# A change to a kernel

A Trainium2 kernel in Tile for eight cores. Each change is traced through the code before it is run; then its result is given, and at the end why.

## The inputs

From the reference program:

~~~python
kernel_name = 'mk_flamingo_gated_d1_seqx_r2_bb7289'
~~~

The reference program's inputs, by name, type and shape, before any split over the cores:

~~~text
x: bfloat16 [8, 512, 2048]
ctx_4096: bfloat16 [8, 512, 2048]
g_xattn: bfloat16 [1]
g_ffn: bfloat16 [1]
L0_ffn_W_base: bfloat16 [2048, 2048]
L0_ffn_b_base: bfloat16 [2048]
L0_ffn_W_gate: bfloat16 [8, 2048]
L0_ffn_W_thr: bfloat16 [2048]
L0_ffn_b_thr: bfloat16 [1]
L0_ffn_A_w: bfloat16 [8, 16, 2048]
L0_ffn_B_w: bfloat16 [8, 2048, 16]
~~~

## The kernel

This version passes the check below. Parts that the changes do not touch are left out, as marked.

~~~python
import numpy as np
import ml_dtypes
import concourse.bass as bass
from concourse import mybir
from concourse.libnrt import CoreAddress, get_dma_mask_from_physical, logical_to_physical_core_id
BF = mybir.dt.bfloat16
F32 = mybir.dt.float32
ALU = mybir.AluOpType
ACT = mybir.ActivationFunctionType
AX = mybir.AxisListType
ALL = ("core_a", "core_b", "hbm")
L, D, H = 512, 2048, 256
NCH, CW = 8, 256
BLK = 4640
OFF_B = 4096
OFF_A = 4096 + 256
def input_shard_spec():
    return {
        "x": (ALL, None, None),
        "ctx_4096": (ALL, None, None),
        "L0_ffn_W_base": (ALL, None),
        "L0_ffn_W_gate": (None, ALL),
        "L0_ffn_W_thr": (ALL,),
        "L0_ffn_A_w": (None, None, ALL),
        "L0_ffn_B_w": (None, ALL, None),
    }
# ... lines 27 to 49 left out
    fw = np.concatenate([head[:128], head[128:], nodc[:128], nodc[128:], np.eye(128)], 1)
    gc = np.concatenate([gcr[:128], gcr[128:], gci[:128], gci[128:]], 1)
    gv = np.concatenate([g[:, :256] for g in (gr[:128], gr[128:], gi[:128], gi[128:])] + [tail[128:]], 1)
    return [np.ascontiguousarray(m.astype(ml_dtypes.bfloat16)) for m in (fw, gc, gv)]
class Buf:
    def __init__(self, tag, make, bufs):
        self.tag, self.make, self.bufs, self.tile = tag, make, bufs, None
    def __getitem__(self, idx):
        if self.tile is None:
            self.tile = self.make()
        return self.tile[idx]
class Op:
    __slots__ = ("eng", "dur", "fn", "touch", "succ", "npred", "prio", "est", "lat", "start", "at", "name")
class Planner:
    HOPS = {
# ... lines 65 to 69 left out
    def __init__(self):
        self.ops, self.last_w, self.last_r = [], {}, {}
        self.users, self.live = {}, {}
    def op(self, eng, dur, fn, r=(), w=(), hold=(), prio=0.0, at=0.0, lat=0.0, after=(), name=""):
        o = Op()
        o.eng, o.dur, o.fn, o.prio, o.at, o.lat, o.name = eng, dur, fn, prio, at, lat, name
        o.succ, o.npred, o.est, o.start = [], 0, at, None
        preds = {id(a): a for a in after}
        data = set()
        for k in r:
            for p in self.last_w.get(k, [])[-1:]:
                preds[id(p)] = p
                data.add(id(p))
        for k in w:
            for p in self.last_w.get(k, [])[-1:] + self.last_r.get(k, []):
                preds[id(p)] = p
        for p in preds.values():
            hop = self.HOPS.get((p.eng, eng), 0.1)
            p.succ.append((o, hop if id(p) in data or p.eng != eng else 0.0))
            o.npred += 1
        for k in r:
            self.last_r.setdefault(k, []).append(o)
        for k in w:
            self.last_w.setdefault(k, []).append(o)
            self.last_r[k] = []
        o.touch = [b for b in dict.fromkeys(list(r) + list(w) + list(hold)) if isinstance(b, Buf)]
        for b in o.touch:
            self.users[b] = self.users.get(b, 0) + 1
        self.ops.append(o)
        return o
    def plan(self, key=None):
        key = key or (lambda o: o.prio)
        users = dict(self.users)
# ... lines 103 to 119 left out
        left = len(self.ops)
        while left:
# ... lines 122 to 148 left out
            for b in o.touch:
                if b not in held:
                    free[b.tag].pop(0)
                    held.add(b)
            end = s + o.dur
            o.start = s
            clock[o.eng] = end
            for b in o.touch:
                users[b] -= 1
                last[b] = max(last.get(b, 0.0), end + o.lat)
                if not users[b]:
                    free[b.tag].append(last[b] + 0.15)
                    free[b.tag].sort()
            for p, hop in o.succ:
                est[p] = max(est[p], end + o.lat + hop)
                npred[p] -= 1
                if not npred[p]:
                    lst = ready[p.eng]
                    lst.append((key(p), num[p], p))
                    lst.sort()
            order.append(o)
            left -= 1
        return order, max(clock.values())
LOADS = "x0 x1 x2 x3 fw c0 gc c1 gv s0 s1 s2 w c2 c3 c4"
PERIOD = 12.8
OFFS = {
    "kfold": 13.47, "K": -5.32, "qfold": 4.65, "Q": 3.12, "PQ": 50.62, "V1": 58.26, "corr": 30.78, "top":
    33.03, "exp": 29.01, "top2": -29.66, "WT": 30.59, "W1": 39.9, "W0": 14.12, "PB": 56.26, "PA": 33.16, "PC":
    -13.13, "D": 34.89, "ev": 68.46, "x2T": 45.56, "cs": 16.52, "prep": 125.65, "ffn": 110.94, "dz": 63.04,
}
ENGS = {
    (kind, j): eng
    for kind, eng, chunks in (
        ("PA0", "DVE", (4, 5, 6)),
        ("PA0", "Pool", (0, 1, 2, 3, 7)),
        ("PA1", "DVE", (3, 4)),
        ("PA1", "Pool", (0, 1, 2, 5, 6, 7)),
        ("PA2", "DVE", (0, 2, 6)),
        ("PA2", "Pool", (1, 3, 4, 5, 7)),
        ("PA3", "DVE", (0, 1, 5, 7)),
        ("PA3", "Pool", (2, 3, 4, 6)),
        ("PA4", "ACT", (0, 5)),
        ("PA4", "DVE", (3, 6)),
        ("PA4", "Pool", (1, 2, 4, 7)),
        ("PB0", "DVE", (4, 5)),
        ("PB0", "Pool", (0, 1, 2, 3, 6, 7)),
        ("PB1", "DVE", (0, 3, 5, 6)),
        ("PB1", "Pool", (1, 2, 4, 7)),
        ("PB2", "DVE", (0, 2, 3, 5, 6, 7)),
        ("PB2", "Pool", (1, 4)),
        ("PB3", "DVE", (6,)),
        ("PB3", "Pool", (0, 1, 2, 3, 4, 5, 7)),
        ("PB4", "ACT", (6, 7)),
        ("PB4", "DVE", (0, 2, 3, 4, 5)),
        ("PB4", "Pool", (1,)),
        ("PC1", "DVE", (0, 1, 4, 7)),
        ("PC1", "Pool", (2, 3, 5, 6)),
        ("PC2", "DVE", (0, 1, 2, 5, 6, 7)),
        ("PC2", "Pool", (3, 4)),
        ("PC4", "ACT", (2, 5, 6, 7)),
        ("PC4", "DVE", (0, 4)),
        ("PC4", "Pool", (1, 3)),
        ("kfold+", "DVE", (1, 3, 5, 6, 7)),
        ("kfold+", "Pool", (0, 2, 4)),
        ("kfold-", "DVE", (0, 4, 5, 6, 7)),
        ("kfold-", "Pool", (1, 2, 3)),
        ("qfold-", "DVE", (0, 1, 5)),
        ("qfold-", "Pool", (2, 3, 4, 7)),
        ("z", "DVE", (1, 3, 4, 5, 6)),
        ("z", "Pool", (0, 2, 7)),
    )
    for j in chunks
}
COST = {
    ("DVE", 1024): 0.602, ("DVE", 512): 0.335, ("DVE", 256): 0.2,
    ("Pool", 1024): 2.07, ("Pool", 512): 1.105, ("Pool", 256): 0.625,
}
COPY = {"DVE": 0.2, "Pool": 0.55, "ACT": 0.55}
def kernel(tc, ins, outs):
    nc = tc.nc
    out = outs[0]
    with (
        tc.sbuf_pool(name="const", bufs=1) as cp,
        tc.sbuf_pool(name="side", bufs=1) as fs,
        tc.psum_pool(name="psum", bufs=1) as pp,
    ):
        pl, fin = build(tc, nc, ins, outs, cp, fs, pp)
        order, _ = pl.plan()
        eng = mybir.EngineType
        with tc.manual_schedule(engines={eng.PE, eng.Activation, eng.DVE, eng.Pool}):
            for o in order:
                o.fn()
        fin()
def build(tc, nc, ins, outs, cp, fs, pp):
    V, S, P, T = nc.vector, nc.scalar, nc.gpsimd, nc.tensor
# ... lines 244 to 249 left out
    recv = nc.dram_tensor("recv_rows", [8, L, D], BF)
    pl = Planner()
    op = pl.op
    work_cm = tc.sbuf_pool(name="work", bufs=1)
    wp = work_cm.__enter__()
    def buf(tag, shape, dtype, bufs, pool=None):
        return Buf(tag, lambda: (pool or wp).tile(shape, dtype, name=tag, bufs=bufs), bufs)
    cfw = cp.tile([128, 1024 + 256 + 128], BF, name="cfw")
    cgc = cp.tile([128, 2048], BF, name="cgc")
    cgv = cp.tile([128, 1024 + 512], BF, name="cgv")
    every = cp.tile([128, 8, BLK], BF, name="every")
    xt = [cp.tile([128, D], BF, name=f"xt_{t}") for t in range(4)]
    xn = cp.tile([128, NCH, 4, CW], BF, name="xn")
    blk = cp.tile([128, BLK], BF, name="blk")
    s1 = cp.tile([128, 4, NCH], F32, name="s1")
    s2 = cp.tile([128, 4, NCH], F32, name="s2")
    tg = cp.tile([128, 2], F32, name="tg")
    nbt = cp.tile([128, 1], F32, name="nbt")
    nhalf = cp.tile([128, 4], F32, name="nhalf")
    small = cp.tile([128, 4], BF, name="small")
    ones = cp.tile([128, 128], BF, name="ones")
    csa = cp.tile([128, 137], F32, name="csa")
    hwT = cp.tile([128, 4, 128], BF, name="hwT")
    identg = cp.tile([128, 128], F32, name="identg")
    st4 = cp.tile([128, 8, 4], F32, name="st4")
    wm = cp.tile([128, 2], F32, name="wm")
    state = {}
    state["prep"] = tc.sbuf_pool(name="prep", bufs=1)
    qp = state["prep"].__enter__()
    wsh = qp.tile([128, 2, D], BF, name="wsh")
    ash = qp.tile([128, 256], BF, name="ash")
    gsh = qp.tile([9, 256], BF, name="gsh")
    bsh = qp.tile([128, 2, 128], BF, name="bsh")
    class Odd:
        def tile(self, *a, **k):
            if "odd" not in state:
                state["prep"].__exit__(None, None, None)
                state["odd_cm"] = tc.sbuf_pool(name="odd", bufs=1, reuse_waits="tile")
                state["odd"] = state["odd_cm"].__enter__()
            return state["odd"].tile(*a, **k)
    odd = Odd()
    def fmat(lt, s):
        return cfw[:, lt * 512 + s * 128 : lt * 512 + s * 128 + 128]
    def fqmat(lt, s):
        return fmat(lt, s) if s else cfw[:, 1024 + lt * 128 : 1024 + lt * 128 + 128]
    def fvmat(lt, s):
        return cgv[:, 1024 + s * 128 : 1024 + s * 128 + 128] if lt else fmat(0, s)
    def gcorr(k):
        return cgc[:, k * 512 : k * 512 + 512]
    def gconv(k, lt):
        return cgv[:, k * 256 + lt * 128 : k * 256 + lt * 128 + 128]
    ident = cfw[:, 1280:1408]
# ... lines 302 to 304 left out
    NCX = 5
    cx = [buf("cx", [128, 4, CW], BF, NCX, fs) for _ in range(NCH)]
    bia = [buf("cx", [128, 1024], BF, NCX, fs) for _ in range(2)]
    def load(at, out_, in_, keys, prio=0.0):
        op("SP", 0.06, lambda: nc.sync.dma_start(out=out_(), in_=in_), w=keys, lat=2.0, at=at, prio=prio)
    loads = {
# ... lines 311 to 329 left out
    for i, n in enumerate(seq):
        dst, src, dur = loads[n]
        (nc.scalar if i in (1, 3, 5, 7) else nc.sync).dma_start(out=dst(), in_=src)
        clock += dur
        when[n] = clock + 0.95
    when["small"] = max(when["s0"], when["s1"], when["s2"])
    when["ab"] = max(when["a"], when["b7"])
    for name in ("fw", "gc", "gv", "small", "w", "ab"):
        op("DMA", 0.0, lambda: None, w=[name], at=when[name])
    for t in range(4):
        op("DMA", 0.0, lambda: None, w=[("x", t, j) for j in range(NCH)], at=when[f"x{t}"])
    for j in range(NCX):
        op("DMA", 0.0, lambda: None, w=[cx[j]], at=when[f"c{j}"])
    def pr(j, off):
        return PERIOD * j + OFFS.get(off, DEF[off])
    def which(kind, j, default):
        return ENGS.get((kind, j), default)
    EN = {"DVE": V, "Pool": P}
    DEF = {
        "kfold": 14.0, "K": 15.0, "qfold": 16.0, "Q": 17.0, "PQ": 18.0, "V1": 19.0, "corr": 20.0, "top": 21.0,
        "exp": 21.0, "top2": 22.0, "WT": 24.0, "W1": 26.0, "W0": 26.5, "PB": 28.0, "PA": 30.0, "PC": 31.0,
        "D": 36.0, "ev": 37.0, "x2T": 44.0, "cs": 40.0, "prep": 30.0, "ffn": 60.0, "dz": 27.0,
    }
    op("Pool", 0.3, lambda: P.memset(nhalf[:], -0.5), w=["nhalf"], prio=-10)
    op("Pool", 0.3, lambda: P.memset(ones[:], 1.0), w=["ones"], prio=-10)
    mv = [buf("mv", [128, 2], F32, 4) for _ in range(4)]
    rs = [buf("rs", [128, 1], F32, 4) for _ in range(4)]
    for t in range(4):
        xk = [("x", t, j) for j in range(NCH)]
        if t != 1:
            st = buf("st", [128, 4, 6], F32, 2)
            for q in range(4):
                op("DVE", 0.61, lambda t=t, q=q, st=st: V.bn_stats(out=st[:, q, :], in_=xt[t][:, q * 512 : (q + 1) * 512]),
                   r=xk, w=[st], prio=-5 + t)
            def f(t=t, st=st):
                V.bn_aggr(out=mv[t][:], in_=st[:].rearrange("p a b -> p (a b)"))
                V.tensor_scalar(out=rs[t][:], in0=mv[t][:, 1:2], scalar1=1e-5, scalar2=None, op0=ALU.add)
            op("DVE", 0.3, f, r=[st], w=[mv[t], rs[t]], prio=-5 + t)
        else:
            ac = buf("ac", [128, 2], F32, 2)
            nm2 = buf("nm2", [128, 1], F32, 2)
            def f(t=t, ac=ac):
                S.activation(out=blk[:, 0:D], in_=xt[t][:], func=ACT.Copy, accum_out=ac[:, 0:1])
            op("ACT", 1.9, f, r=xk, w=[ac, "junk"], prio=-5 + t)
            def f(t=t, ac=ac, nm2=nm2):
                V.tensor_scalar(out=mv[t][:, 0:1], in0=ac[:, 0:1], scalar1=1.0 / D, scalar2=None, op0=ALU.mult)
                V.tensor_scalar(out=nm2[:], in0=mv[t][:, 0:1], scalar1=-1.0, scalar2=None, op0=ALU.mult)
            op("DVE", 0.14, f, r=[ac], w=[mv[t], nm2], prio=-6)
            def f(t=t, ac=ac, nm2=nm2):
                S.activation(out=blk[:, 0:D], in_=xt[t][:], func=ACT.Square, bias=nm2[:], accum_out=ac[:, 1:2])
            op("ACT", 1.9, f, r=xk + [nm2], w=[ac, "junk"], prio=-5 + t)
            def f(t=t, ac=ac):
                V.tensor_scalar(out=rs[t][:], in0=ac[:, 1:2], scalar1=1.0 / D, scalar2=1e-5, op0=ALU.mult, op1=ALU.add)
            op("DVE", 0.07, f, r=[ac], w=[rs[t]], prio=-6)
        def f(t=t):
            P.tensor_tensor(out=rs[t][:], in0=rs[t][:], in1=nhalf[:, 0:1], op=ALU.pow)
        op("Pool", 0.6, f, r=[rs[t], "nhalf"], w=[rs[t]], prio=-5)
        def f(t=t):
            V.tensor_scalar(
                out=xn[:, :, t, :], in0=xt[t][:].rearrange("p (j c) -> p j c", j=NCH),
                scalar1=mv[t][:, 0:1], scalar2=rs[t][:], op0=ALU.subtract, op1=ALU.mult,
            )
        op("DVE", 0.723, f, r=xk + [mv[t], rs[t]], w=[("xn", t, j) for j in range(NCH)], prio=-4)
    def f():
        S.activation(out=tg[:], in_=small[:, 0:2], func=ACT.Tanh)
    op("ACT", 0.2, f, r=["small"], w=["tg"], prio=0)
    op("DVE", 0.1, lambda: V.tensor_scalar(out=nbt[:], in0=small[:, 2:3], scalar1=0.5, scalar2=None, op0=ALU.mult),
       r=["small"], w=["nbt"], prio=0)
    op("DVE", 0.22, lambda: V.tensor_scalar(out=identg[:], in0=ident, scalar1=tg[:, 0:1], scalar2=None, op0=ALU.mult),
       r=["tg", "fw"], w=["identg"], prio=0)
    for o in range(2):
        def f(o=o):
            S.activation(out=blk[:, 0:D], in_=wsh[:, o, :], func=ACT.Copy, scale=1.0 / D, accum_out=wm[:, o : o + 1])
        op("ACT", 1.9, f, r=["w"], w=["junk", ("wm", o)], prio=pr(0, "prep"))
        def f(o=o):
            V.tensor_scalar(out=wsh[:, o, :], in0=wsh[:, o, :], scalar1=wm[:, o : o + 1], scalar2=None, op0=ALU.subtract)
# ... lines 406 to 409 left out
        def f(q=q, pt=pt):
            for k in range(4):
                for o in range(2):
                    T.transpose(
                        pt[:, k * 256 + o * 128 : k * 256 + o * 128 + 128],
                        wsh[:, o, (4 * q + k) * 128 : (4 * q + k) * 128 + 128],
                        ident,
                    )
        last_prep.append(op("PE", 0.6, f, r=["fw", ("wc", 0), ("wc", 1)], w=[pt], prio=pr(0, "prep")))
        def f(q=q, pt=pt):
            S.copy(out=blk[:, q * 1024 : (q + 1) * 1024], in_=pt[:])
        op("ACT", 0.9, f, r=[pt], w=["junk", ("blk", q)], prio=pr(0, "prep"))
    pt = buf("fw", [128, 1024], BF, 3, pp)
    def f(pt=pt):
        for o in range(2):
            T.transpose(pt[:, o * 128 : o * 128 + 128], bsh[:, o, :], ident)
            T.transpose(pt[:, 256 + o * 256 : 256 + o * 256 + 128], ash[:, o * 128 : o * 128 + 128], ident)
            T.transpose(
                pt[:, 256 + o * 256 + 128 : 256 + o * 256 + 137], gsh[:, o * 128 : o * 128 + 128], ident[0:9, 0:9]
            )
    last_prep.append(op("PE", 0.5, f, r=["fw", "ab"], w=[pt], prio=pr(0, "prep")))
    def f(pt=pt):
        S.copy(out=blk[:, OFF_B : OFF_B + 256], in_=pt[:, 0:256])
        S.copy(
            out=blk[:, OFF_A : OFF_A + 274].rearrange("p (a b) -> p a b", a=2),
            in_=pt[:, 256:768].rearrange("p (a b) -> p a b", a=2)[:, :, 0:137],
        )
    op("ACT", 0.8, f, r=[pt], w=[("blk", 4)], prio=pr(0, "prep"))
    op("DVE", 0.1, lambda: V.memset(blk[:, OFF_A + 274 : BLK], 0.0), w=[("blk", 5)], prio=-3)
    def f():
        with tc.collective(replica_groups=[list(range(8))], shared_outs=[every[:]], sems=1) as cc:
            inc = cc.remote_dma_broadcast_einops(every[:], blk[:], remote_sem=cc.sems[0], repeat="R p f -> S p R f")
            cc.wait_inc(cc.sems[0], inc, acquire=[every[:]])
    op("Pool", 1.0, f, r=[("blk", q) for q in range(6)], w=["every"], prio=-3, lat=32.0)
    def forward(j, tag, mats, rhs, r, bufs, kind):
        o = buf(tag, [128, 4, CW], BF, bufs)
        last = None
        for h in range(2):
            ps = buf("fw", [128, 2, CW], F32, 3, pp)
            def f(h=h, ps=ps):
                for i in range(2):
                    for lt in range(2):
                        T.matmul(ps[:, i, :], mats(lt, 2 * h + i), rhs(lt, 2 * h + i), start=lt == 0, stop=lt == 1)
            last = op("PE", 0.56, f, r=r + ["fw"], w=[ps], hold=[o], prio=pr(j, kind))
            op("ACT", 0.48, lambda h=h, ps=ps: S.copy(out=o[:, 2 * h : 2 * h + 2, :], in_=ps[:]),
               r=[ps], w=[o], prio=pr(j, kind))
        return o, last
    def product(j, X, Y, tag, kind, dflt, bufs, pool=None):
        e1, e2, e3, e4, e5 = (which(kind + str(i), j, dflt[i]) for i in range(5))
        t1 = buf("t1" + e1[0], [128, 4, CW], BF, 2 if e1 == "DVE" else 1)
        o = buf(tag, [128, 4, CW], BF, bufs, pool)
        p = pr(j, kind)
        op(e1, COST[e1, 1024], lambda: EN[e1].tensor_tensor(out=t1[:], in0=X[:], in1=Y[:], op=ALU.mult),
           r=[X, Y], w=[t1], hold=[o], prio=p)
        for a, b, e in ((0, 2, e2), (2, 0, e3)):
            op(e, COST[e, 512],
               lambda a=a, b=b, e=EN[e]: e.tensor_tensor(
                   out=o[:, a : a + 2, :], in0=X[:, a : a + 2, :], in1=Y[:, b : b + 2, :], op=ALU.mult),
               r=[X, Y], w=[o], prio=p)
        op(e4, COST[e4, 512],
           lambda: EN[e4].tensor_tensor(out=o[:, 2:4, :], in0=o[:, 2:4, :], in1=o[:, 0:2, :], op=ALU.subtract),
           r=[o], w=[o], prio=p)
        op(e4, COST[e4, 512],
           lambda: EN[e4].tensor_tensor(out=o[:, 0:2, :], in0=t1[:, 0:2, :], in1=t1[:, 2:4, :], op=ALU.add),
           r=[t1], w=[o], prio=p)
        if e5:
            def f():
                dst, src = o[0:1, 0:4:2, :], t1[0:1, 0:4:2, :]
                S.copy(out=dst, in_=src) if e5 == "ACT" else EN[e5].tensor_copy(out=dst, in_=src)
            op(e5, COPY[e5], f, r=[t1], w=[o], prio=p)
        return o
    last_w0 = None
    for j in range(NCH):
        c0 = j * CW
        if j >= NCX:
            load(24.0, lambda j=j: cx[j][:], ctx_v[:, :, c0 : c0 + CW], [cx[j]], prio=j)
        vrow = buf("vrow", [1, CW], BF, 2)
        load(20.0, lambda vrow=vrow: vrow[:], ctx_d[0, 511:512, c0 : c0 + CW], [vrow], prio=j)
        def fold(tag, src, r, kind, bufs):
            o = buf(tag, [128, 4, CW], BF, bufs)
            for i, alu in enumerate((ALU.add, ALU.subtract)):
                e = which(kind + "+-"[i], j, "DVE")
                op(e, COST[e, 512],
                   lambda i=i, alu=alu, e=EN[e]: e.tensor_tensor(
                       out=o[:, 2 * i : 2 * i + 2, :], in0=src()[:, 0:2, :], in1=src()[:, 2:4, :], op=alu),
                   r=r, w=[o], prio=pr(j, kind))
            return o
        kab = fold("kab", lambda j=j: cx[j], [cx[j]], "kfold", 2)
        K, _ = forward(j, "K", fmat, lambda lt, s, a=kab: a[:, 2 * (s % 2) + lt, :], [kab], 4, "K")
        xnk = [("xn", t, j) for t in range(4)]
        qab = fold("qab", lambda j=j: xn[:, j], xnk, "qfold", 1)
        Q, _ = forward(j, "Q", fqmat, lambda lt, s, a=qab: a[:, 2 * (s % 2) + lt, :], [qab], 2, "Q")
        PQ = product(j, Q, K, "PQ", "PQ", ["DVE"] * 4 + [None], 2)
        V1, _ = forward(j, "V1", fvmat, lambda lt, s, j=j: cx[j][:, 2 + lt, :], [cx[j], "gv"], 4, "V1")
        WT = buf("WT", [128, 4, CW], BF, 2)
        for b in range(2):
            cb = b * 128
            co = buf("corr", [128, L], F32, 2, pp)
            m = buf("m", [128, 16], F32, 3)
            nm = buf("nm", [128, 1], F32, 3)
            c2 = buf("c2", [128, L], F32, 1)
            e = buf("e", [128, L], BF, 2)
            e12 = buf("e12", [128, 12], F32, 2)
            sm = buf("sm", [128, 1], F32, 3)
            W = e
            dg = buf("dg", [128, 128], BF, 1)
            wt = buf("wt", [128, 4, 128], F32, 1, pp)
            d = 0.01 * b
            def f(cb=cb, co=co, PQ=PQ):
                for k in range(4):
                    T.matmul(co[:], PQ[:, k, cb : cb + 128], gcorr(k), start=k == 0, stop=k == 3)
            op("PE", 1.08, f, r=[PQ, "gc"], w=[co], prio=pr(j, "corr") + d)
            op("DVE", 0.6, lambda co=co, m=m: V.max(out=m[:, 0:8], in_=co[:]), r=[co], w=[m], prio=pr(j, "top") + d)
            op("DVE", 0.07,
               lambda m=m, nm=nm: V.tensor_scalar(out=nm[:], in0=m[:, 0:1], scalar1=-1.0, scalar2=None, op0=ALU.mult),
# ... lines 525 to 540 left out
            op("DVE", 0.075, lambda sm=sm: V.reciprocal(out=sm[:], in_=sm[:]), r=[sm], w=[sm], prio=pr(j, "top2") + d)
            op("ACT", 0.28, lambda sm=sm, dg=dg: S.activation(out=dg[:], in_=identg[:], func=ACT.Copy, scale=sm[:]),
               r=[sm, "identg"], w=[dg], prio=pr(j, "exp") + d)
            def f(W=W, dg=dg, wt=wt):
                for k in range(4):
                    T.matmul(wt[:, k, :], W[:, k * 128 : k * 128 + 128], dg[:], start=True, stop=True)
            op("PE", 0.32, f, r=[W, dg], w=[wt], hold=[WT], prio=pr(j, "WT") + d)
            op("ACT", 0.48, lambda cb=cb, wt=wt, WT=WT: S.copy(out=WT[:, :, cb : cb + 128], in_=wt[:]),
               r=[wt], w=[WT], prio=pr(j, "WT") + d)
        W1, _ = forward(j, "W1", fmat, lambda lt, s, a=WT: a[:, 2 + lt, :], [WT], 2, "W1")
        z = buf("z", [1, CW], BF, 1)
        ez = which("z", j, "Pool")
        op(ez, COST[ez, 256],
           lambda vrow=vrow, W1=W1, z=z, e=EN[ez]: e.tensor_tensor(out=z[:], in0=vrow[:], in1=W1[0:1, 0, :], op=ALU.mult),
           r=[vrow, W1], w=[z], prio=pr(j, "dz"))
        W0, last_w0 = forward(j, "W0", fmat, lambda lt, s, a=WT: a[:, lt, :], [WT], 2, "W0")
        pool = odd if j % 2 else wp
        sfx = "o" if j % 2 else ""
        end = j == NCH - 1
        gate = last_prep if j == 1 else []
        n0 = len(pl.ops)
        PB = product(j, V1, W1, "PB" + sfx, "PB", ["DVE", "Pool", "Pool", "DVE", "DVE"] if end else ["Pool"] * 5, 1, pool)
        PA = product(
            j, K, W0, "PA" + sfx, "PA", ["DVE"] * 5 if end else ["Pool", "DVE", "DVE", "DVE", "Pool"], 1, pool
        )
        PC = product(j, V1, W0, "PC" + sfx, "PC", ["DVE"] * 5 if end else ["DVE", "DVE", "DVE", "DVE", "ACT"], 1, pool)
        for g in gate:
            for o in pl.ops[n0:]:
                g.succ.append((o, 0.0))
                o.npred += 1
        for h in range(2):
            srcs = [PC] if h else [PA, PB]
            ps = buf("ov", [128, 2, CW], F32, 2, pp)
            for lt in range(2):
                t = 2 * h + lt
                def f(t=t, lt=lt, ps=ps, srcs=srcs, c0=c0, h=h, z=z):
                    T.matmul(ps[:, lt, :], ident, xt[t][:, c0 : c0 + CW], start=True, stop=False)
                    if h:
                        T.matmul(ps[:, lt, :], ones[0:1, :], z[:], start=False, stop=False)
                    for src in srcs:
                        for k in range(4):
                            T.matmul(
                                ps[:, lt, :], gconv(k, lt), src[:, k, :], start=False, stop=k == 3 and src is srcs[-1]
                            )
                last_d = op("PE", 0.134 * (1 + h + 4 * len(srcs)), f, r=srcs + [("x", t, j), "gv", "fw"] + ([z, "ones"] if h else []), w=[ps], prio=pr(j, "D"))
            def f(h=h, ps=ps, j=j, c0=c0):
                for lt in range(2):
                    t = 2 * h + lt
                    S.activation(
                        out=xt[t][:, c0 : c0 + CW], in_=ps[:, lt, :], func=ACT.Copy, accum_out=s1[:, t, j : j + 1]
                    )
            op("ACT", 0.80, f, r=[ps], w=[("x", 2 * h, j), ("x", 2 * h + 1, j), ("s1", j, h)], prio=pr(j, "ev"))
            def f(h=h, ps=ps, j=j):
                for lt in range(2):
                    t = 2 * h + lt
                    S.activation(
                        out=ps[:, lt, :], in_=ps[:, lt, :], func=ACT.Square, accum_out=s2[:, t, j : j + 1]
                    )
            op("ACT", 0.72, f, r=[ps], w=[ps, ("s2", j, h)], prio=pr(j, "ev") + 0.5)
        pt = buf("wt", [128, 4, CW], BF, 1, pp)
        def f(pt=pt, c0=c0):
            for t in range(4):
                for b in range(2):
                    T.transpose(pt[:, t, b * 128 : b * 128 + 128], xt[t][:, c0 + b * 128 : c0 + b * 128 + 128], ident)
        op("PE", 0.6, f, r=[("x", t, j) for t in range(4)] + ["fw"], w=[pt], prio=pr(j, "x2T"))
        op("ACT", 0.9, lambda pt=pt, j=j: S.copy(out=xn[:, j], in_=pt[:]), r=[pt], w=xnk, prio=pr(j, "x2T"))
    FF = PERIOD * NCH + DEF["ffn"]
    for i in range(2):
        load(90.0, lambda i=i: bia[i][:], ins["L0_ffn_b_base"][i * 1024 : i * 1024 + 1024].partition_broadcast(128),
             [bia[i]], prio=NCH + i)
        op("DVE", 0.3,
           lambda i=i: V.tensor_scalar(out=bia[i][:], in0=bia[i][:], scalar1=tg[:, 1:2], scalar2=None, op0=ALU.mult),
           r=[bia[i], "tg"], w=[bia[i]], prio=FF)
    ca = buf("corr", [128, 137], F32, 2, pp)
    def amat(k):
        a0 = OFF_A + (k % 2) * 137
        return every[:, k // 2, a0 : a0 + 137]
    def f():
        for k in range(16):
            T.matmul(ca[:], ones[:], amat(k), start=k == 0, stop=k == 15)
    op("PE", 1.3, f, r=["every", "ones"], w=[ca], prio=FF - 20, after=[last_w0])
    op("ACT", 0.3, lambda: S.copy(out=csa[:], in_=ca[:]), r=[ca], w=["csa"], prio=FF - 20)
    mean, ex2, rstd, nmean, rg, rh = (st4[:, i, :] for i in range(6))
    def f():
        V.tensor_reduce(out=mean, in_=s1[:], axis=AX.X, op=ALU.add)
        V.tensor_reduce(out=ex2, in_=s2[:], axis=AX.X, op=ALU.add)
        V.tensor_scalar(out=nmean, in0=mean, scalar1=-1.0 / D, scalar2=None, op0=ALU.mult)
        V.tensor_scalar(out=ex2, in0=ex2, scalar1=1.0 / D, scalar2=1e-5, op0=ALU.mult, op1=ALU.add)
        V.tensor_tensor(out=mean, in0=nmean, in1=nmean, op=ALU.mult)
        V.tensor_tensor(out=ex2, in0=ex2, in1=mean, op=ALU.subtract)
        V.tensor_scalar(out=ex2, in0=ex2, scalar1=1e-5, scalar2=None, op0=ALU.max)
    op("DVE", 1.55, f, r=[(k, j, h) for k in ("s1", "s2") for j in range(NCH) for h in range(2)], w=["ex2"], prio=FF - 20)
    op("Pool", 0.6, lambda: P.tensor_tensor(out=rstd, in0=ex2, in1=nhalf[:], op=ALU.pow), r=["ex2"], w=["rstd"], prio=FF - 20)
    def f():
        V.tensor_scalar(out=rg, in0=rstd, scalar1=tg[:, 1:2], scalar2=None, op0=ALU.mult)
        V.tensor_scalar(out=rh, in0=rstd, scalar1=0.5, scalar2=None, op0=ALU.mult)
    op("DVE", 0.2, f, r=["rstd", "tg"], w=["rg"], prio=FF - 20)
    xT = [[("xn", t, j) for j in range(NCH)] for t in range(4)]
    for t in range(4):
        hg = buf("corr", [128, 137], F32, 2, pp)
        hs = buf("hs", [128, 137], F32, 1, fs)
        mx = buf("mx", [128, 1], F32, 2, fs)
        ge = buf("ge", [128, 8], F32, 2, fs)
        gs = buf("gs", [128, 1], F32, 2, fs)
        th = buf("th", [128, 1], F32, 2, fs)
        hw = buf("hw", [128, 8, 16], BF, 2, fs)
        pt2 = buf("wt", [128, 128], BF, 1, pp)
        base = FF + 18.0 * t - 10
        def f(t=t, hg=hg):
            for k in range(16):
                T.matmul(hg[:], xn[:, k // 2, t, (k % 2) * 128 : (k % 2) * 128 + 128], amat(k), start=k == 0, stop=k == 15)
        op("PE", 1.3, f, r=xT[t] + ["every"], w=[hg], prio=base, after=[last_w0])
        def f(t=t, hg=hg, hs=hs, mx=mx):
            V.scalar_tensor_tensor(
                out=hs[:], in0=csa[:], scalar=nmean[:, t : t + 1], in1=hg[:], op0=ALU.mult, op1=ALU.add
            )
            V.tensor_reduce(out=mx[:], in_=hs[:, 128:136], axis=AX.X, op=ALU.max)
            V.tensor_scalar(
                out=mx[:], in0=mx[:], scalar1=rstd[:, t : t + 1], scalar2=-1.0, op0=ALU.mult, op1=ALU.mult
            )
        op("DVE", 0.73, f, r=[hg, "csa", "ex2", "rg"], w=[hs, mx], prio=base)
        def f(t=t, hs=hs, mx=mx, ge=ge, gs=gs, th=th):
            S.activation(
                out=ge[:], in_=hs[:, 128:136], func=ACT.Exp, bias=mx[:], scale=rstd[:, t : t + 1], accum_out=gs[:]
            )
            S.activation(out=th[:], in_=hs[:, 136:137], func=ACT.Tanh, bias=nbt[:], scale=rh[:, t : t + 1])
        op("ACT", 0.66, f, r=[hs, mx, "rg", "nbt"], w=[ge, gs, th], prio=base)
        def f(hs=hs, ge=ge, gs=gs, th=th, hw=hw):
            V.reciprocal(out=gs[:], in_=gs[:])
            V.tensor_scalar(out=th[:], in0=th[:], scalar1=0.0625, scalar2=0.0625, op0=ALU.mult, op1=ALU.add)
            V.tensor_scalar(out=ge[:], in0=ge[:], scalar1=gs[:], scalar2=th[:], op0=ALU.mult, op1=ALU.subtract)
            V.tensor_scalar(out=ge[:], in0=ge[:], scalar1=0.0, scalar2=None, op0=ALU.max)
            V.tensor_reduce(out=gs[:], in_=ge[:], axis=AX.X, op=ALU.add)
            V.tensor_scalar(out=gs[:], in0=gs[:], scalar1=0.0, scalar2=gs[:], op0=ALU.is_equal, op1=ALU.add)
            V.reciprocal(out=gs[:], in_=gs[:])
            V.tensor_scalar(out=ge[:], in0=ge[:], scalar1=gs[:], scalar2=2.0, op0=ALU.mult, op1=ALU.mult)
            V.tensor_tensor(
                out=hw[:],
                in0=hs[:, 0:128].rearrange("p (e r) -> p e r", e=8),
                in1=ge[:].unsqueeze(2).broadcast_to([128, 8, 16]),
                op=ALU.mult,
            )
        op("DVE", 2.2, f, r=[hs, ge, gs, th], w=[ge, gs, th, hw], prio=base)
        op("PE", 0.1, lambda hw=hw, pt2=pt2: T.transpose(pt2[:], hw[:].rearrange("p e r -> p (e r)"), ident),
           r=[hw], w=[pt2], prio=base)
        op("DVE", 0.15, lambda t=t, pt2=pt2: V.tensor_copy(out=hwT[:, t, :], in_=pt2[:]), r=[pt2], w=[("hwT", t)], prio=base)
        for i in range(2):
            op("Pool", 2.1,
               lambda t=t, i=i: P.tensor_tensor(
                   out=xt[t][:, i * 1024 : i * 1024 + 1024], in0=xt[t][:, i * 1024 : i * 1024 + 1024], in1=bia[i][:], op=ALU.add),
               r=[bia[i]], w=[("x", t, 4 * i + q) for q in range(4)], prio=base)
    for t in range(4):
        for o in range(4):
            fw = (4 * t + o) % 5 < 3
            ps = buf("fw" if fw else "ov", [128, 2, 256], F32, 3 if fw else 2, pp)
            base = FF + 18.0 * t + 4.5 * o
            for j in range(NCH):
                def f(t=t, o=o, ps=ps, j=j):
                    for b in range(2):
                        k = 2 * j + b
                        T.matmul(
                            ps[:], xn[:, j, t, b * 128 : b * 128 + 128],
                            every[:, 2 * o : 2 * o + 2, k * 256 : k * 256 + 256], start=k == 0, stop=False,
                        )
                op("PE", 0.53, f, r=[("xn", t, j), "every"], w=[ps], prio=base, after=[last_w0 if fw else last_d])
            def f(t=t, o=o, ps=ps):
                T.matmul(ps[:], hwT[:, t, :], every[:, 2 * o : 2 * o + 2, OFF_B : OFF_B + 256], start=False, stop=True)
            op("PE", 0.264, f, r=[("hwT", t), "every"], w=[ps], prio=base)
            def f(t=t, o=o, ps=ps):
                V.scalar_tensor_tensor(
                    out=xt[t][:, o * 512 : (o + 1) * 512], in0=ps[:].rearrange("p a b -> p (a b)"),
                    scalar=rg[:, t : t + 1], in1=xt[t][:, o * 512 : (o + 1) * 512], op0=ALU.mult, op1=ALU.add,
                )
            op("DVE", 0.66, f, r=[ps, "rg"], w=[("x", t, 2 * o), ("x", t, 2 * o + 1)], prio=base)
    def piece(b, r, t, o):
        return b[r, t * 128 : t * 128 + 128, o * 512 : (o + 1) * 512]
    NDR = 8
    def fin():
        if "odd" in state:
            state["odd_cm"].__exit__(None, None, None)
        work_cm.__exit__(None, None, None)
        with (
            tc.sbuf_pool(name="recv", bufs=1, reuse_waits="tile") as rp,
        ):
            rsb = rp.tile([128, 16 - NDR, 7, 512], BF, name="rsb")
            with tc.collective(replica_groups=[list(range(8))], shared_outs=[recv[:, :, :], rsb[:]], sems=16) as cc:
                for arm in tc.SwitchCoreId([mybir.EngineType.Pool, mybir.EngineType.SP], n=128):
# ... lines 728 to 730 left out
                    if rank:
                        dst = logical_to_physical_core_id(root, 0)
                        addr = CoreAddress.from_physical(dst)
                        for i in range(16):
                            t, o = divmod(i, 4)
# ... lines 736 to 762 left out
~~~

## The check

Each version is built for the chip and then run in the instruction-level simulator with its race detector on. The run must end, and the outputs must be finite and agree with the reference within bounds. A version can fail by a data race, a semaphore race, a deadlock, NaN or inf, wrong values, a read of memory that it has not written, or a refusal by the build. The simulator fills memory that was never written with NaN and refuses most reads of bytes that still belong to an earlier tile. Tile gives a tile its slot at its first write; tiles of one tag take their slots in the order in which the code first writes them, while other ready work may be reordered; a deadlock over slots is found when the kernel is built. The race detector takes semaphore waits and drains, with what follows from them, as order. Queue order serves between TensorE's matmuls and transposes, except in the row-tile case below; on another engine it does not order a compute instruction's write after an earlier compute instruction's read, whatever the distance. It also counts as data races, when nothing orders them, two engines on one PSUM bank and 32-partition quadrant, reads included; two matmuls from different row tiles of one tiling mode into one bank and quadrant; and two Pool instructions in which different Q7 cores both read or both write the same 16 partitions, the cores being counted from each operand's start partition. A wait on an engine's compute instruction covers its earlier compute instructions. Most reads of SBUF or PSUM bytes last written under another tensor's name are refused, padding included.

## Change 1, to the kernel above

~~~diff
--- before.py
+++ after.py
@@ -169,56 +169,10 @@
             order.append(o)
             left -= 1
         return order, max(clock.values())
-LOADS = "x0 x1 x2 x3 fw c0 gc c1 gv s0 s1 s2 w c2 c3 c4"
-PERIOD = 12.8
-OFFS = {
-    "kfold": 13.47, "K": -5.32, "qfold": 4.65, "Q": 3.12, "PQ": 50.62, "V1": 58.26, "corr": 30.78, "top":
-    33.03, "exp": 29.01, "top2": -29.66, "WT": 30.59, "W1": 39.9, "W0": 14.12, "PB": 56.26, "PA": 33.16, "PC":
-    -13.13, "D": 34.89, "ev": 68.46, "x2T": 45.56, "cs": 16.52, "prep": 125.65, "ffn": 110.94, "dz": 63.04,
-}
-ENGS = {
-    (kind, j): eng
-    for kind, eng, chunks in (
-        ("PA0", "DVE", (4, 5, 6)),
-        ("PA0", "Pool", (0, 1, 2, 3, 7)),
-        ("PA1", "DVE", (3, 4)),
-        ("PA1", "Pool", (0, 1, 2, 5, 6, 7)),
-        ("PA2", "DVE", (0, 2, 6)),
-        ("PA2", "Pool", (1, 3, 4, 5, 7)),
-        ("PA3", "DVE", (0, 1, 5, 7)),
-        ("PA3", "Pool", (2, 3, 4, 6)),
-        ("PA4", "ACT", (0, 5)),
-        ("PA4", "DVE", (3, 6)),
-        ("PA4", "Pool", (1, 2, 4, 7)),
-        ("PB0", "DVE", (4, 5)),
-        ("PB0", "Pool", (0, 1, 2, 3, 6, 7)),
-        ("PB1", "DVE", (0, 3, 5, 6)),
-        ("PB1", "Pool", (1, 2, 4, 7)),
-        ("PB2", "DVE", (0, 2, 3, 5, 6, 7)),
-        ("PB2", "Pool", (1, 4)),
-        ("PB3", "DVE", (6,)),
-        ("PB3", "Pool", (0, 1, 2, 3, 4, 5, 7)),
-        ("PB4", "ACT", (6, 7)),
-        ("PB4", "DVE", (0, 2, 3, 4, 5)),
-        ("PB4", "Pool", (1,)),
-        ("PC1", "DVE", (0, 1, 4, 7)),
-        ("PC1", "Pool", (2, 3, 5, 6)),
-        ("PC2", "DVE", (0, 1, 2, 5, 6, 7)),
-        ("PC2", "Pool", (3, 4)),
-        ("PC4", "ACT", (2, 5, 6, 7)),
-        ("PC4", "DVE", (0, 4)),
-        ("PC4", "Pool", (1, 3)),
-        ("kfold+", "DVE", (1, 3, 5, 6, 7)),
-        ("kfold+", "Pool", (0, 2, 4)),
-        ("kfold-", "DVE", (0, 4, 5, 6, 7)),
-        ("kfold-", "Pool", (1, 2, 3)),
-        ("qfold-", "DVE", (0, 1, 5)),
-        ("qfold-", "Pool", (2, 3, 4, 7)),
-        ("z", "DVE", (1, 3, 4, 5, 6)),
-        ("z", "Pool", (0, 2, 7)),
-    )
-    for j in chunks
-}
+LOADS = "fw c0 x0 x1 x2 c1 x3 gv gc c2 s0 s1 s2 w c3 c4"
+PERIOD = 12.0
+OFFS = {}
+ENGS = {}
 COST = {
     ("DVE", 1024): 0.602, ("DVE", 512): 0.335, ("DVE", 256): 0.2,
     ("Pool", 1024): 2.07, ("Pool", 512): 1.105, ("Pool", 256): 0.625,
@@ -261,8 +215,7 @@
     xt = [cp.tile([128, D], BF, name=f"xt_{t}") for t in range(4)]
     xn = cp.tile([128, NCH, 4, CW], BF, name="xn")
     blk = cp.tile([128, BLK], BF, name="blk")
-    s1 = cp.tile([128, 4, NCH], F32, name="s1")
-    s2 = cp.tile([128, 4, NCH], F32, name="s2")
+    st2 = cp.tile([128, 4, 4, 6], F32, name="st2")
     tg = cp.tile([128, 2], F32, name="tg")
     nbt = cp.tile([128, 1], F32, name="nbt")
     nhalf = cp.tile([128, 4], F32, name="nhalf")
@@ -271,7 +224,8 @@
     csa = cp.tile([128, 137], F32, name="csa")
     hwT = cp.tile([128, 4, 128], BF, name="hwT")
     identg = cp.tile([128, 128], F32, name="identg")
-    st4 = cp.tile([128, 8, 4], F32, name="st4")
+    st4 = cp.tile([128, 6, 4], F32, name="st4")
+    mvs = cp.tile([128, 4, 2], F32, name="mvs")
     wm = cp.tile([128, 2], F32, name="wm")
     state = {}
     state["prep"] = tc.sbuf_pool(name="prep", bufs=1)
@@ -348,7 +302,7 @@
     DEF = {
         "kfold": 14.0, "K": 15.0, "qfold": 16.0, "Q": 17.0, "PQ": 18.0, "V1": 19.0, "corr": 20.0, "top": 21.0,
         "exp": 21.0, "top2": 22.0, "WT": 24.0, "W1": 26.0, "W0": 26.5, "PB": 28.0, "PA": 30.0, "PC": 31.0,
-        "D": 36.0, "ev": 37.0, "x2T": 44.0, "cs": 40.0, "prep": 30.0, "ffn": 60.0, "dz": 27.0,
+        "D": 36.0, "ev": 37.0, "x2T": 44.0, "cs": 40.0, "stat": 80.0, "prep": 30.0, "ffn": 60.0, "dz": 27.0,
     }
     op("Pool", 0.3, lambda: P.memset(nhalf[:], -0.5), w=["nhalf"], prio=-10)
     op("Pool", 0.3, lambda: P.memset(ones[:], 1.0), w=["ones"], prio=-10)
@@ -454,30 +408,31 @@
             op("ACT", 0.48, lambda h=h, ps=ps: S.copy(out=o[:, 2 * h : 2 * h + 2, :], in_=ps[:]),
                r=[ps], w=[o], prio=pr(j, kind))
         return o, last
-    def product(j, X, Y, tag, kind, dflt, bufs, pool=None):
-        e1, e2, e3, e4, e5 = (which(kind + str(i), j, dflt[i]) for i in range(5))
-        t1 = buf("t1" + e1[0], [128, 4, CW], BF, 2 if e1 == "DVE" else 1)
-        o = buf(tag, [128, 4, CW], BF, bufs, pool)
+    def tt(e, n, key, out_, in0, in1, alu, r, w, p, hold=()):
+        return op(
+            e, COST[e, n],
+            lambda e=EN[e]: e.tensor_tensor(out=out_(), in0=in0(), in1=in1(), op=alu),
+            r=r, w=w, prio=p, hold=hold,
+        )
+    def terms(j, X, Y, tag1, n1, o, kind, dflt):
+        t1 = buf(tag1, [128, 4, CW], BF, n1)
         p = pr(j, kind)
-        op(e1, COST[e1, 1024], lambda: EN[e1].tensor_tensor(out=t1[:], in0=X[:], in1=Y[:], op=ALU.mult),
-           r=[X, Y], w=[t1], hold=[o], prio=p)
-        for a, b, e in ((0, 2, e2), (2, 0, e3)):
-            op(e, COST[e, 512],
-               lambda a=a, b=b, e=EN[e]: e.tensor_tensor(
-                   out=o[:, a : a + 2, :], in0=X[:, a : a + 2, :], in1=Y[:, b : b + 2, :], op=ALU.mult),
-               r=[X, Y], w=[o], prio=p)
-        op(e4, COST[e4, 512],
-           lambda: EN[e4].tensor_tensor(out=o[:, 2:4, :], in0=o[:, 2:4, :], in1=o[:, 0:2, :], op=ALU.subtract),
-           r=[o], w=[o], prio=p)
-        op(e4, COST[e4, 512],
-           lambda: EN[e4].tensor_tensor(out=o[:, 0:2, :], in0=t1[:, 0:2, :], in1=t1[:, 2:4, :], op=ALU.add),
-           r=[t1], w=[o], prio=p)
-        if e5:
+        e = [which(kind + str(i), j, dflt[i]) for i in range(3)]
+        tt(e[0], 1024, kind, lambda: t1[:], lambda: X[:], lambda: Y[:], ALU.mult, [X, Y], [t1], p, hold=[o])
+        for i, (a, b) in enumerate(((0, 2), (2, 0))):
+            tt(e[1 + i], 512, kind, lambda a=a: o[:, a : a + 2, :], lambda a=a: X[:, a : a + 2, :],
+               lambda b=b: Y[:, b : b + 2, :], ALU.mult, [X, Y], [o], p)
+        return t1
+    def gather(j, t1, o, kind, dflt):
+        p = pr(j, kind)
+        e = [which(kind + str(i), j, dflt[i - 3]) for i in range(3, 6)]
+        tt(e[0], 512, kind, lambda: o[:, 2:4, :], lambda: o[:, 2:4, :], lambda: o[:, 0:2, :], ALU.subtract, [o], [o], p)
+        tt(e[1], 512, kind, lambda: o[:, 0:2, :], lambda: t1[:, 0:2, :], lambda: t1[:, 2:4, :], ALU.add, [t1], [o], p)
+        if e[2]:
             def f():
                 dst, src = o[0:1, 0:4:2, :], t1[0:1, 0:4:2, :]
-                S.copy(out=dst, in_=src) if e5 == "ACT" else EN[e5].tensor_copy(out=dst, in_=src)
-            op(e5, COPY[e5], f, r=[t1], w=[o], prio=p)
-        return o
+                S.copy(out=dst, in_=src) if e[2] == "ACT" else EN[e[2]].tensor_copy(out=dst, in_=src)
+            op(e[2], COPY[e[2]], f, r=[t1], w=[o], prio=p)
     last_w0 = None
     for j in range(NCH):
         c0 = j * CW
@@ -499,7 +454,9 @@
         xnk = [("xn", t, j) for t in range(4)]
         qab = fold("qab", lambda j=j: xn[:, j], xnk, "qfold", 1)
         Q, _ = forward(j, "Q", fqmat, lambda lt, s, a=qab: a[:, 2 * (s % 2) + lt, :], [qab], 2, "Q")
-        PQ = product(j, Q, K, "PQ", "PQ", ["DVE"] * 4 + [None], 2)
+        PQ = buf("PQ", [128, 4, CW], BF, 2)
+        t1 = terms(j, Q, K, "t1", 2, PQ, "PQ", ["DVE"] * 3)
+        gather(j, t1, PQ, "PQ", ["DVE", "DVE", None])
         V1, _ = forward(j, "V1", fvmat, lambda lt, s, j=j: cx[j][:, 2 + lt, :], [cx[j], "gv"], 4, "V1")
         WT = buf("WT", [128, 4, CW], BF, 2)
         for b in range(2):
@@ -559,17 +516,23 @@
         end = j == NCH - 1
         gate = last_prep if j == 1 else []
         n0 = len(pl.ops)
-        PB = product(j, V1, W1, "PB" + sfx, "PB", ["DVE", "Pool", "Pool", "DVE", "DVE"] if end else ["Pool"] * 5, 1, pool)
-        PA = product(
-            j, K, W0, "PA" + sfx, "PA", ["DVE"] * 5 if end else ["Pool", "DVE", "DVE", "DVE", "Pool"], 1, pool
-        )
-        PC = product(j, V1, W0, "PC" + sfx, "PC", ["DVE"] * 5 if end else ["DVE", "DVE", "DVE", "DVE", "ACT"], 1, pool)
+        PA = buf("PA" + sfx, [128, 4, CW], BF, 1, pool)
+        PB = buf("t2B", [128, 4, CW], BF, 1)
+        PC = buf("PC" + sfx, [128, 4, CW], BF, 1, pool)
+        t1b = terms(j, V1, W1, "t1B", 1, PB, "PB", ["DVE", "Pool", "DVE"] if end else ["Pool"] * 3)
+        t1c = terms(j, V1, W0, "t1", 2, PC, "PC", ["DVE"] * 3)
+        gather(j, t1c, PC, "PC", ["DVE", "DVE", "DVE" if end else "ACT"])
+        t1a = terms(j, K, W0, "t1A", 1, PA, "PA", ["DVE"] * 3 if end else ["Pool", "DVE", "DVE"])
+        for i, (x, y) in enumerate(((t1a, t1b), (PA, PB))):
+            tt(which(f"PS{i}", j, "DVE"), 1024, "PA", lambda x=x: x[:], lambda x=x: x[:], lambda y=y: y[:], ALU.add,
+               [x, y], [x], pr(j, "PA"))
+        gather(j, t1a, PA, "PA", ["DVE", "DVE", "DVE" if end else "ACT"])
         for g in gate:
             for o in pl.ops[n0:]:
                 g.succ.append((o, 0.0))
                 o.npred += 1
         for h in range(2):
-            srcs = [PC] if h else [PA, PB]
+            srcs = [PC] if h else [PA]
             ps = buf("ov", [128, 2, CW], F32, 2, pp)
             for lt in range(2):
                 t = 2 * h + lt
@@ -583,20 +546,16 @@
                                 ps[:, lt, :], gconv(k, lt), src[:, k, :], start=False, stop=k == 3 and src is srcs[-1]
                             )
                 last_d = op("PE", 0.134 * (1 + h + 4 * len(srcs)), f, r=srcs + [("x", t, j), "gv", "fw"] + ([z, "ones"] if h else []), w=[ps], prio=pr(j, "D"))
-            def f(h=h, ps=ps, j=j, c0=c0):
-                for lt in range(2):
-                    t = 2 * h + lt
-                    S.activation(
-                        out=xt[t][:, c0 : c0 + CW], in_=ps[:, lt, :], func=ACT.Copy, accum_out=s1[:, t, j : j + 1]
-                    )
-            op("ACT", 0.80, f, r=[ps], w=[("x", 2 * h, j), ("x", 2 * h + 1, j), ("s1", j, h)], prio=pr(j, "ev"))
-            def f(h=h, ps=ps, j=j):
-                for lt in range(2):
-                    t = 2 * h + lt
-                    S.activation(
-                        out=ps[:, lt, :], in_=ps[:, lt, :], func=ACT.Square, accum_out=s2[:, t, j : j + 1]
-                    )
-            op("ACT", 0.72, f, r=[ps], w=[ps, ("s2", j, h)], prio=pr(j, "ev") + 0.5)
+            for lt in range(2):
+                t = 2 * h + lt
+                op("ACT", 0.307, lambda t=t, lt=lt, ps=ps, c0=c0: S.copy(out=xt[t][:, c0 : c0 + CW], in_=ps[:, lt, :]),
+                   r=[ps], w=[("x", t, j)], prio=pr(j, "ev"))
+        if j % 2:
+            for t in range(4):
+                q = j // 2
+                op("DVE", 0.61,
+                   lambda t=t, q=q: V.bn_stats(out=st2[:, t, q, :], in_=xt[t][:, q * 512 : (q + 1) * 512]),
+                   r=[("x", t, j - 1), ("x", t, j)], w=[("st2", t)], prio=pr(j, "stat"))
         pt = buf("wt", [128, 4, CW], BF, 1, pp)
         def f(pt=pt, c0=c0):
             for t in range(4):
@@ -620,21 +579,21 @@
             T.matmul(ca[:], ones[:], amat(k), start=k == 0, stop=k == 15)
     op("PE", 1.3, f, r=["every", "ones"], w=[ca], prio=FF - 20, after=[last_w0])
     op("ACT", 0.3, lambda: S.copy(out=csa[:], in_=ca[:]), r=[ca], w=["csa"], prio=FF - 20)
-    mean, ex2, rstd, nmean, rg, rh = (st4[:, i, :] for i in range(6))
-    def f():
-        V.tensor_reduce(out=mean, in_=s1[:], axis=AX.X, op=ALU.add)
-        V.tensor_reduce(out=ex2, in_=s2[:], axis=AX.X, op=ALU.add)
-        V.tensor_scalar(out=nmean, in0=mean, scalar1=-1.0 / D, scalar2=None, op0=ALU.mult)
-        V.tensor_scalar(out=ex2, in0=ex2, scalar1=1.0 / D, scalar2=1e-5, op0=ALU.mult, op1=ALU.add)
-        V.tensor_tensor(out=mean, in0=nmean, in1=nmean, op=ALU.mult)
-        V.tensor_tensor(out=ex2, in0=ex2, in1=mean, op=ALU.subtract)
-        V.tensor_scalar(out=ex2, in0=ex2, scalar1=1e-5, scalar2=None, op0=ALU.max)
-    op("DVE", 1.55, f, r=[(k, j, h) for k in ("s1", "s2") for j in range(NCH) for h in range(2)], w=["ex2"], prio=FF - 20)
-    op("Pool", 0.6, lambda: P.tensor_tensor(out=rstd, in0=ex2, in1=nhalf[:], op=ALU.pow), r=["ex2"], w=["rstd"], prio=FF - 20)
-    def f():
-        V.tensor_scalar(out=rg, in0=rstd, scalar1=tg[:, 1:2], scalar2=None, op0=ALU.mult)
-        V.tensor_scalar(out=rh, in0=rstd, scalar1=0.5, scalar2=None, op0=ALU.mult)
-    op("DVE", 0.2, f, r=["rstd", "tg"], w=["rg"], prio=FF - 20)
+    rstd, nmean, rg, rh = (st4[:, i, :] for i in range(2, 6))
+    for t in range(4):
+        p = FF - 20 + 18.0 * t
+        one = slice(t, t + 1)
+        def f(t=t, one=one):
+            V.bn_aggr(out=mvs[:, t, :], in_=st2[:, t].rearrange("p a b -> p (a b)"))
+            V.tensor_scalar(out=rstd[:, one], in0=mvs[:, t, 1:2], scalar1=1e-5, scalar2=None, op0=ALU.add)
+            V.tensor_scalar(out=nmean[:, one], in0=mvs[:, t, 0:1], scalar1=-1.0, scalar2=None, op0=ALU.mult)
+        op("DVE", 0.45, f, r=[("st2", t)], w=[("ex2", t)], prio=p)
+        op("Pool", 0.6, lambda one=one: P.tensor_tensor(out=rstd[:, one], in0=rstd[:, one], in1=nhalf[:, one], op=ALU.pow),
+           r=[("ex2", t)], w=[("rstd", t)], prio=p)
+        def f(one=one):
+            V.tensor_scalar(out=rg[:, one], in0=rstd[:, one], scalar1=tg[:, 1:2], scalar2=None, op0=ALU.mult)
+            V.tensor_scalar(out=rh[:, one], in0=rstd[:, one], scalar1=0.5, scalar2=None, op0=ALU.mult)
+        op("DVE", 0.14, f, r=[("rstd", t), "tg"], w=[("rg", t)], prio=p)
     xT = [[("xn", t, j) for j in range(NCH)] for t in range(4)]
     for t in range(4):
         hg = buf("corr", [128, 137], F32, 2, pp)
@@ -658,13 +617,13 @@
             V.tensor_scalar(
                 out=mx[:], in0=mx[:], scalar1=rstd[:, t : t + 1], scalar2=-1.0, op0=ALU.mult, op1=ALU.mult
             )
-        op("DVE", 0.73, f, r=[hg, "csa", "ex2", "rg"], w=[hs, mx], prio=base)
+        op("DVE", 0.73, f, r=[hg, "csa", ("ex2", t), ("rg", t)], w=[hs, mx], prio=base)
         def f(t=t, hs=hs, mx=mx, ge=ge, gs=gs, th=th):
             S.activation(
                 out=ge[:], in_=hs[:, 128:136], func=ACT.Exp, bias=mx[:], scale=rstd[:, t : t + 1], accum_out=gs[:]
             )
             S.activation(out=th[:], in_=hs[:, 136:137], func=ACT.Tanh, bias=nbt[:], scale=rh[:, t : t + 1])
-        op("ACT", 0.66, f, r=[hs, mx, "rg", "nbt"], w=[ge, gs, th], prio=base)
+        op("ACT", 0.66, f, r=[hs, mx, ("rg", t), "nbt"], w=[ge, gs, th], prio=base)
         def f(hs=hs, ge=ge, gs=gs, th=th, hw=hw):
             V.reciprocal(out=gs[:], in_=gs[:])
             V.tensor_scalar(out=th[:], in0=th[:], scalar1=0.0625, scalar2=0.0625, op0=ALU.mult, op1=ALU.add)
@@ -688,7 +647,7 @@
             op("Pool", 2.1,
                lambda t=t, i=i: P.tensor_tensor(
                    out=xt[t][:, i * 1024 : i * 1024 + 1024], in0=xt[t][:, i * 1024 : i * 1024 + 1024], in1=bia[i][:], op=ALU.add),
-               r=[bia[i]], w=[("x", t, 4 * i + q) for q in range(4)], prio=base)
+               r=[bia[i], ("st2", t)], w=[("x", t, 4 * i + q) for q in range(4)], prio=base)
     for t in range(4):
         for o in range(4):
             fw = (4 * t + o) % 5 < 3
@@ -711,7 +670,7 @@
                     out=xt[t][:, o * 512 : (o + 1) * 512], in0=ps[:].rearrange("p a b -> p (a b)"),
                     scalar=rg[:, t : t + 1], in1=xt[t][:, o * 512 : (o + 1) * 512], op0=ALU.mult, op1=ALU.add,
                 )
-            op("DVE", 0.66, f, r=[ps, "rg"], w=[("x", t, 2 * o), ("x", t, 2 * o + 1)], prio=base)
+            op("DVE", 0.66, f, r=[ps, ("rg", t)], w=[("x", t, 2 * o), ("x", t, 2 * o + 1)], prio=base)
     def piece(b, r, t, o):
         return b[r, t * 128 : t * 128 + 128, o * 512 : (o + 1) * 512]
     NDR = 8
~~~

### Trace

1. The hunks in order.
 - `LOADS` is reordered, `PERIOD` becomes 12.0, and `OFFS` and `ENGS` are emptied.
 - In `cp`, `s1`/`s2` go, `st2` [128,4,4,6] and `mvs` [128,4,2] arrive, and `st4` shrinks to six rows.
 - `DEF` gains "stat".
 - `product` splits into `tt`, `terms` and `gather`. The tags `t1D`, `t1P`, `PB`, `PBo` go; `t1`, `t1A`, `t1B`, `t2B` come.
 - PQ uses the new helpers. PA and PB are summed before one gather, and `srcs` for h=0 is `[PA]`.
 - Evacuation becomes one `S.copy` per t. `bn_stats` on xt replaces the accumulators.
 - The statistics become per-t, with keys `("ex2", t)`, `("rstd", t)`, `("rg", t)`. The bias adds also read `("st2", t)`.

2. Is every offset still found with empty tables? `pr` uses `OFFS.get(off, DEF[off])`, and "stat" is in `DEF`. `which` falls back to its default. The odd `LOADS` positions 1, 3, 5, 7 are c0, x1, c1, gv. c0 to c4 still appear in rising order, so the five `cx` slots are first written in order. The remainder of `seq` is left out.

3. Do the closures bind correctly? `tt` takes `e=EN[e]` as a default, and its other lambdas are bound by their callers (`a=a`, `b=b`, `x=x`, `y=y`). `gather` slices `dflt[i - 3]` for i = 3, 4, 5, giving three entries. "ACT" appears only in the last one, which tests `e[2] == "ACT"` before indexing `EN`. That holds for j=0, j=4 and j=7.

4. Does the merged product keep its value? With t1a = K·W0 and t1b = V1·W1, `out=x[:]` stores t1a+t1b in t1a; the second trip stores PA+PB in PA. `gather` then forms `o[:,2:4] - o[:,0:2]`, next overwrites `o[:,0:2]` with the two t1a halves added, then copies row 0 from t1a. All of these are linear in the summed terms, and gconv is linear, so one src stands for two. What changes is extra bf16 rounding. The overwrite cannot precede the subtract: both list `o` in `w`, and the subtract also reads it.

5. Could a slot be reused too early? `tt` passes X, Y and `[t1]` to `op`, and `touch` counts each. PB at `t2B` is written by its terms and read by sum i=1, its last user. t1b ends at sum i=0. The single-slot tags `t1B` and `t2B` therefore turn over once per j. `t1` with two slots serves PQ and PC; each use ends in its own gather, which needs no further `t1` slot, so no cycle is visible. The planner's selection lines are left out.

6. Are the new statistics written before being read? At j=1,3,5,7, `bn_stats` writes `st2[:, t, q, :]` for q=0,1,2,3, reading both x chunks. j=1 covers columns 0:512, j=7 covers 1536:2048. All four write `("st2", t)`, so `bn_aggr` follows the last one. It fills `mvs`, then rstd and nmean in st4 rows 2 and 3. Pool's pow follows `("ex2", t)`, and rg and rh follow `("rstd", t)`. The readers of `rstd`, `nmean`, `rg`, `rh` list `("rg", t)` or a buffer after it.

7. Do the later xt writes overtake a read? The bias add writes all four x keys of its half, so it comes after their readers, `bn_stats` and the transpose among them; it also reads `("st2", t)`. Each evacuation copy reads `ps`, whose latest planned write is the lt=1 matmul group, so it does not run beside a matmul into that bank. The removed ACT Square wrote into `ps`; nothing later read that square. The first matmul of each half starts its group, and the halves are sequential.

8. Are operands legal? ScalarE reads PSUM fp32 and writes bf16 SBUF. `bn_stats` takes 512 bf16 columns. `pow` on Pool works in SBUF only. All starts are at partition 0.

9. Does the SBUF still fit? The prior sum, with 32-byte rounding, is close, so it is formed in bytes.
 - `cp`: 2816+4096+3072+74240+16384+16384+9280 = 126272. Then s1/s2 256, ones 256, csa 576, hwT 1024, identg 512, st4 128, and five small tiles 160 give 129184.
 - `fs`: cx 10240, hs 576, mx/ge/gs/th 256, hw 512, giving 11584.
 - `prep`: 8192+512+512+512 = 9728.
 - `wp` chunk buffers of 2048: kab 2, K 4, qab 1, Q 2, PQ 2, V1 4, WT 2, W1 2, W0 2 make 21. Add t1D 2, t1P 1, PB, PA, PC: 27, giving 55296.
 - `wp` rest: mv 128, rs 128, st 192, ac 64, nm2 64, vrow 1024, z 512, m 192, nm 96, c2 2048, e 2048, e12 128, sm 96, dg 256, giving 6976.
 The total before is 212768. The Trainium skill's SBUF page gives 224 KiB less 16 KiB of descriptor scratch, 212992. The passing code fits with 224 bytes left.

10. After the change, `wp` holds 21 plus t1 2, t1B, t1A, t2B, PA, PC: 28 buffers, 57344, up 2048. In `cp`, st2 384 replaces 256, st4 becomes 96 and mvs adds 32, up 128. The total is 214944, 1952 over.

11. Does the smaller odd pool give it back? Odd falls from three buffers to two, 6144 to 4096, but it opens only after `state["prep"].__exit__`. The peak above `wp` is prep's 9728 in both versions. `t2B`, `t1A`, `PA` and `PC` are needed at j=0, while the gate holds j=1's products until `last_prep`. Leaving out the late `fs` tiles (1344) would still give 213600. Less rounding of small tiles would narrow that to near the limit, so the allocator's exact rule matters and is not shown.

12. The arithmetic, ordering and keys of the rewrite hold. The one open fault is space: the extra 2 KiB slot in `work`, while `prep` is alive, passes the usable partition by 1952 bytes. It would be met at the build, before any run. The forecast is a refusal for lack of SBUF, with real doubt over when the allocator counts late tiles.

Verdict before the run: the build refuses it (chance of passing: 42 in 100).

### Result

The version was refused by the build.

~~~text
ValueError: Not enough space for pool "prep" with 9.5 kb per partition, max_allocated=0 in MemoryType.SB. There was 7.4375 kb per partition left
Pool allocated at kernel.py:262
~~~

## Trying a fix

Steps 9 to 12 foresaw it. `prep` needs 9.5 kb, 9728 bytes; 7.4375 kb, 7616, remain: 2112 must be freed. Moving late tiles `hwT` (1024), `csa` (576) and `hs` (576) into `odd`, which follows `prep`, frees 2176 and keeps every working-buffer slot.

~~~diff
--- before.py
+++ after.py
@@ -222,6 +222,4 @@
     small = cp.tile([128, 4], BF, name="small")
     ones = cp.tile([128, 128], BF, name="ones")
-    csa = cp.tile([128, 137], F32, name="csa")
-    hwT = cp.tile([128, 4, 128], BF, name="hwT")
     identg = cp.tile([128, 128], F32, name="identg")
     st4 = cp.tile([128, 6, 4], F32, name="st4")
@@ -243,4 +241,6 @@
             return state["odd"].tile(*a, **k)
     odd = Odd()
+    csa = buf("csa", [128, 137], F32, 1, odd)
+    hwT = buf("hwT", [128, 4, 128], BF, 1, odd)
     def fmat(lt, s):
         return cfw[:, lt * 512 + s * 128 : lt * 512 + s * 128 + 128]
@@ -598,5 +598,5 @@
     for t in range(4):
         hg = buf("corr", [128, 137], F32, 2, pp)
-        hs = buf("hs", [128, 137], F32, 1, fs)
+        hs = buf("hs", [128, 137], F32, 1, odd)
         mx = buf("mx", [128, 1], F32, 2, fs)
         ge = buf("ge", [128, 8], F32, 2, fs)
~~~

`prep` should fit with 64 bytes spare. `odd` grows to 4096 + 2176 = 6272 bytes, still below 9728. The moved tiles are first written after `every` arrives, hence after the prep transposes. The small margin, left-out uses of `csa` or `hwT`, and a slot deadlock or race hidden by the refusal remain as risks; the unchanged slot counts and data order weigh towards passing. Chance of passing: 77 in 100.

The patched version passed the check.

The run confirms that `prep` now fits and that the check finds no other fault; the patched version was not run on a chip. The 64 spare bytes are a count that no run printed. The patch cures the fault by placement, adds no order the code lacked, and gives up no slot or part of the change. By that count all three moves are needed; none was tested alone. `hw` (512) could move likewise.

## Why change 1 failed

The rule comes from the message: a pool that exceeds what is left per partition, while the pools below it are open, is refused. Growth from the change is 2048 in `work` and 128 in `const`, 2176 in all, against a shortage of 2112. So the passing kernel had 64 bytes beyond `prep`'s need, and that margin protected it.

On a chip. The build refuses this version, so no program exists and nothing reaches a chip.

The trace in hindsight. The forecast was right, by the right cause; steps 9 to 11 decided it. Step 9, "224 bytes left", is false: the message less the recounted growth gives 64. Step 10, "1952 over", is false: 9728 less 7616 is 2112; step 12 repeats it with "by 1952 bytes". The printed tiles do add up to the trace's totals, so the 160 bytes missing come from something it did not count, perhaps in left-out lines.

Step 11's doubt is settled: without the 1344 bytes of late `fs` tiles the trace's excess would be only 608, so they are evidently counted. The patched version agrees: moving `hs` out of `fs` was part of what made `prep` fit, by the count. Steps 2 and 5 leaned partly on left-out lines, but the refusal does not turn on them.

To carry over. When a rewrite splits or renames pool tags, recount slots per tag for each set of pools that are open together, and compare the largest sum with what a partition has. A saving in a pool that opens only after another closes gives nothing back while that other pool is open. With a margin of tens of bytes, one more 2048-byte slot decides it.
